# A change to a kernel

A Trainium2 kernel in raw Bass for eight cores. Each change is traced through the code before it is run; then its result is given, and at the end why.

## The inputs

From the reference program:

~~~python
kernel_name = 'mk_seq_preln_d1_jaxref_2048_523892'
def setup_inputs(seed: int = 0):
    np.random.seed(seed)
    _w = jnp.asarray
    def _L0_attn_setup():
        import jax, jax.numpy as jnp
        import numpy as np
        DIM = 2048
        N_HEAD = 16
        HEAD_DIM = DIM // N_HEAD
        key = jax.random.key(seed)
        k1, k2, k3 = jax.random.split(key, 3)
        B, N = (8, 4096)
        x = jax.random.normal(k1, (B, N, DIM), dtype=jnp.float32)
        w_qkv = jax.random.normal(k2, (3 * DIM, DIM), dtype=jnp.float32) * DIM ** (-0.5)
        w_proj = jax.random.normal(k3, (DIM, DIM), dtype=jnp.float32) * DIM ** (-0.5)
        return {'x': x, 'w_qkv': w_qkv, 'w_proj': w_proj}
    _L0_attn_in = _L0_attn_setup()
    def _L0_ffn_setup():
        import jax, jax.numpy as jnp
        import numpy as np
        LHS_BITS = 8
        RHS_BITS = 8
        def fake_quant(x, bits, axes):
            qmax = 2.0 ** (bits - 1) - 1.0
            amax = jnp.max(jnp.abs(x), axis=axes, keepdims=True)
            scale = jnp.where(amax > 0, amax / qmax, jnp.ones_like(amax))
            q = jnp.clip(jnp.round(x / scale), -qmax, qmax) * scale
            return x + jax.lax.stop_gradient(q - x)
        key = jax.random.key(seed)
        k1, k2, k3 = jax.random.split(key, 3)
        B, S, D, F = (4, 2048, 2048, 2048)
        x = jax.random.normal(k1, (B, S, D), dtype=jnp.float32)
        kernel = jax.random.normal(k2, (D, F), dtype=jnp.float32) * (1.0 / np.sqrt(D))
        bias = jax.random.normal(k3, (F,), dtype=jnp.float32) * 0.02
        return {'x': x, 'kernel': kernel, 'bias': bias}
    _L0_ffn_in = _L0_ffn_setup()
    _d = {
        "L0_attn_x": _L0_attn_in["x"],
        "L0_attn_w_qkv": _L0_attn_in["w_qkv"],
        "L0_attn_w_proj": _L0_attn_in["w_proj"],
        "L0_ffn_kernel": _L0_ffn_in["kernel"],
        "L0_ffn_bias": _L0_ffn_in["bias"],
    }
    _x0 = _d["L0_attn_x"]
    _d["L0_attn_x"] = jax.random.normal(jax.random.fold_in(jax.random.key(seed), 1), (1, 8192, 2048), dtype=_x0.dtype)
    del _x0
    return _d
~~~

## The kernel

This version passes the check below.

~~~python
import numpy as np
import ml_dtypes
import concourse.bass as bass
import concourse.mybir as mybir
from concourse.bass_utils import run_bass_kernel_spmd
BF = ml_dtypes.bfloat16
F32 = mybir.dt.float32
BF16 = mybir.dt.bfloat16
AF = mybir.ActivationFunctionType
ALU = mybir.AluOpType
AX = mybir.AxisListType
NL, D, H, HD, E = 1024, 2048, 16, 128, 6144
NT, NC, NE, NG = 8, 16, 48, 32
SCALE = float(HD) ** -0.5
EPS = 1e-5
GUARD = 1e-30
Q = 1.0 / 127.0
MAGIC = 12582912.0
NW = 6
HEADE = 4
TAILE = NW
PREP0, PREPN = 4, 4
JOBS = ([(e, 0) for e in range(HEADE)] + [(e, 1) for e in range(HEADE)]
        + [(e, h) for e in range(HEADE, NE - TAILE) for h in range(2)]
        + [(e, 0) for e in range(NE - TAILE, NE)]
        + [(e, 1) for e in range(NE - TAILE, NE)])
NJ = len(JOBS)
JIDX = {jb: j for j, jb in enumerate(JOBS)}
NQ = NJ - TAILE
P0 = TAILE
Y0 = P0 + 32
NS = Y0 + 32
YORD = ([(k, u) for u in range(4) for k in range(2)]
        + [(k, u) for k in range(2, NT) for u in range(4)])
YIDX = {ku: y for y, ku in enumerate(YORD)}
L0, LP = P0 + 5, 6
WP_WITH = {20: (0, 0), 23: (0, 1), 26: (1, 0), 29: (1, 1), 41: (0, 2), 42: (0, 3),
           43: (1, 2), 44: (1, 3), 45: (2, 0), 46: (2, 1), 47: (2, 2)}
SLOTB = (0, 1, 5)
def _qbank(j):
    if j >= NQ:
        return SLOTB[(j - NQ) % 3]
    return j % 5 if j < NQ - 10 else j % 3
QBANK = [_qbank(j) for j in range(NJ)]
QPREV = [max([i for i in range(j) if QBANK[i] == QBANK[j]], default=None)
         for j in range(NJ)]
def build_program():
    nc = bass.Bass("TRN2", target_bir_lowering=False)
    d_xatt = nc.dram_tensor("x_att", [NL, D], F32, kind="ExternalInput").ap()
    d_xres = nc.dram_tensor("x_res", [NL, D], F32, kind="ExternalInput").ap()
    d_wqkv = nc.dram_tensor("wqkv", [128 * NE, D], F32, kind="ExternalInput").ap()
    d_wp = nc.dram_tensor("wp", [512, 8192], F32, kind="ExternalInput").ap()
    d_wk = nc.dram_tensor("wk", [D, D], F32, kind="ExternalInput").ap()
    d_bias = nc.dram_tensor("bias", [1, D], F32, kind="ExternalInput").ap()
    d_ident = nc.dram_tensor("ident", [128, 128], BF16, kind="ExternalInput").ap()
    d_neg = nc.dram_tensor("neg", [128, 128], BF16, kind="ExternalInput").ap()
    d_out = nc.dram_tensor("out", [NL, D], F32, kind="ExternalOutput").ap()
    d_kq = nc.dram_tensor("kq_spill", [512, 8192], BF16).ap()
    d_bq = nc.dram_tensor("bq_spill", [1, D], F32).ap()
    BASE = 16640
    def A(name, shape, dt, offset):
        return nc.alloc_sbuf_tensor_at(name, shape, dt, offset=BASE + offset)
    aT = A("aT", [128, 16384], BF16, offset=0)
    qT = A("qT", [128, 16384], BF16, offset=32768)
    kT = A("kT", [128, 16384], BF16, offset=65536)
    vT = A("vT", [128, 16384], BF16, offset=98304)
    wpq = [A(f"wpq{u}", [128, 8192], BF16,
             offset=131072 + 16384 * u) for u in range(4)]
    wqb = [A(f"wqb{i}", [128, 2048], BF16, offset=180224 + 4096 * i)
           for i in range(NW)]
    Ebuf = [A(f"Ebuf{i}", [128, 512], BF16, offset=204800 + 1024 * i)
            for i in range(3)]
    aTT = [A(f"aTT{i}", [128, 512], BF16, offset=207872 + 1024 * i)
           for i in range(3)]
    zero = A("zero", [128, 128], BF16, offset=204800)
    ident = A("ident", [128, 128], BF16, offset=210944)
    neg = A("neg", [128, 128], BF16, offset=211200)
    cols = A("cols", [128, 312], F32, offset=211456)
    xbuf = [A(f"xbuf{t}", [128, 2048], F32,
              offset=(131072 + 8192 * t) if t < 6 else (65536 + 8192 * (t - 6)))
            for t in range(NT)]
    abuf = [A(f"abuf{i}", [128, 2048], BF16, offset=81920 + 4096 * i)
            for i in range(4)]
    wkf = [A(f"wkf{i}", [128, 2048], F32, offset=163840 + 8192 * i)
           for i in range(2)]
    kqr = [A(f"kqr{i}", [128, 2048], BF16, offset=155648 + 4096 * i)
           for i in range(2)]
    wkz = A("wkz", [128, 2048], F32, offset=139264)
    bia = A("bia", [128, 2048], F32, offset=65536)
    kM = A("kM", [128, 128], F32, offset=204800)
    kMT = A("kMT", [128, 128], F32, offset=205312)
    kE = A("kE", [128, 256], F32, offset=205824)
    kRow = [A(f"kRow{i}", [128, 256], F32, offset=206848 + 2048 * i)
            for i in range(2)]
    kSm = A("kSm", [128, 32], F32, offset=207872)
    sT = qT
    xqT = A("xqT", [128, 16384], BF16, offset=32768)
    xr = A("xr", [128, 16384], F32, offset=65536)
    kq = [A(f"kq{u}", [128, 8192], BF16,
            offset=16384 if u == 0 else 131072 + 16384 * (u - 1))
          for u in range(4)]
    V8 = [A(f"V8{i}", [128, 2048], BF16, offset=4096 * i) for i in range(2)]
    zb = A("zb", [128, 2048], F32, offset=8192)
    qx = A("qx", [128, 2048], BF16, offset=196608)
    bqb = A("bqb", [128, 2048], F32, offset=0)
    tt = [A(f"tt{i}", [128, 2048], F32,
            offset=180224 + 8192 * i if i < 2 else 200704) for i in range(3)]
    def cc(i, n=1):
        return cols[:, i:i + n]
    C_BN = [0, 24]
    C_BN2 = [48, 72]
    C_MV = [96 + 2 * t for t in range(8)]
    C_RS = [112 + t for t in range(8)]
    C_NB = [120 + t for t in range(8)]
    C_KA, C_KS, C_KR = 128, 129, 130
    C_NM = [164, 168]
    C_DEN = [180, 184]
    C_RD = [188, 192]
    C_MV2 = [196 + 2 * t for t in range(8)]
    C_NMU = [212 + t for t in range(8)]
    C_RS2 = [220 + t for t in range(8)]
    C_AM = [228 + t for t in range(8)]
    C_SC = [287 + t for t in range(8)]
    C_RR = [244 + t for t in range(8)]
    C_SX = [252 + t for t in range(8)]
    C_YM = [260, 262]
    C_SY = [268 + t for t in range(8)]
    C_RY = [276 + t for t in range(8)]
    C_EPS = 284
    C_NMG = 286
    pF = [nc.alloc_psum_tensor(f"pF{i}", [128, 512], F32) for i in range(6)]
    pH = [nc.alloc_psum_tensor(f"pH{i}", [128, 1024], BF16) for i in range(2)]
    sems, cnt = {}, {}
    def S_(name):
        if name not in sems:
            sems[name] = nc.semaphore(name).__enter__()
            cnt[name] = 0
        return sems[name]
    def inc(instr, name, k=1):
        h = S_(name)
        instr.then_inc(h, k)
        cnt[name] += k
        return (name, cnt[name])
    def wt(eng, handle):
        eng.wait_ge(S_(handle[0]), handle[1])
    def xr_half(b, h):
        c0 = 8192 * h + 1024 * b
        return xr[:, c0:c0 + 1024]
    def xr_quarter(b, u):
        c0 = 8192 * (u // 2) + 1024 * b + 512 * (u % 2)
        return xr[:, c0:c0 + 512]
    def xr_tile(b):
        return xr.rearrange("p (h b c) -> p b h c", h=2, b=8)[:, b, :, :]
    def halves(tile):
        return tile.rearrange("p (h c) -> p h c", h=2)
    def qkv_dst(e, h):
        T = (qT, kT, vT)[e // 16]
        return T.rearrange("p (x i t) -> p i x t", x=128, i=16, t=8)[
            :, e % 16, 64 * h:64 * h + 64, :]
    def qkv_src(j):
        return pF[QBANK[j]][:, :].rearrange("p (x t) -> p x t", x=64, t=8)
    def at_dst(t, hb):
        n0 = 128 * (t % 4)
        return aT.rearrange("p (h c n) -> p h c n", h=2, c=NC)[
            :, t // 4, 8 * hb:8 * hb + 8, n0:n0 + 128]
    def wait_job_evac(eng, j):
        if j % 2 == 0:
            eng.wait_ge(S_("qEvV"), j // 2 + 1)
        else:
            eng.wait_ge(S_("qEvS"), j // 2 + 1)
    with nc.Block() as blk:
        @blk.sync
        def _(sync):
            for t in range(NT):
                inc(sync.dma_start(xbuf[t][:, :],
                                   d_xatt[128 * t:128 * (t + 1), :]),
                    f"xL{t}", 16)
                if t == 0:
                    inc(sync.dma_start(ident[:, :], d_ident[:, :]), "cL", 16)
            inc(sync.dma_start(neg[:, :], d_neg[:, :]), "cN", 16)
            sync.wait_ge(S_("qMM"), 4)
            inc(sync.dma_start(wkf[0][:, :], d_wk[0:128, :]), "kL0", 16)
            inc(sync.dma_start(wkf[1][:, :], d_wk[128:256, :]), "kL1", 16)
            sync.wait_ge(S_("qMM"), 5)
            inc(sync.dma_start(bia[:, :], d_bias.partition_broadcast(128)),
                "bL", 16)
            sync.wait_ge(S_("bQ"), 1)
            inc(sync.dma_start(d_bq[:, :], bia[0:1, :]), "bSt", 16)
            for ft in range(NC):
                sync.wait_ge(S_("kZ"), ft + 1)
                if ft + 2 < NC:
                    inc(sync.dma_start(
                        wkf[ft % 2][:, :],
                        d_wk[128 * (ft + 2):128 * (ft + 3), :]),
                        f"kL{ft % 2}", 16)
                u, f4 = ft // 4, ft % 4
                sync.wait_ge(S_("kQ"), ft + 1)
                inc(sync.dma_start(
                    d_kq[128 * u:128 * (u + 1), 2048 * f4:2048 * (f4 + 1)],
                    kqr[ft % 2][:, :]), f"kSp{ft % 2}", 16)
            def v_transpose(b):
                if b == 0:
                    sync.wait_ge(S_("qEvV"), NQ // 2)
                    sync.wait_ge(S_("qEvS"), NQ // 2)
                elif b == 4:
                    sync.wait_ge(S_("qEvV"), NJ // 2)
                    sync.wait_ge(S_("qEvS"), NJ // 2)
                if b >= 2:
                    sync.wait_ge(S_("tO"), 4 * b - 4)
                inc(sync.dma_start_transpose(
                    V8[b % 2].rearrange("p (c n) -> p c n", c=NC),
                    vT[:, 2048 * b:2048 * (b + 1)]), f"vT{b}", 16)
            def e_transpose(g):
                sync.wait_ge(S_("vNm"), g + 1)
                if g >= 3:
                    sync.wait_ge(S_("tO"), g - 2)
                inc(sync.dma_start_transpose(
                    aTT[g % 3].rearrange("p (j n) -> p j n", j=4),
                    Ebuf[g % 3][:, :]), f"eT{g % 3}", 16)
            def l_transpose(b):
                sync.wait_ge(S_("lQ"), 2 * b + 2)
                inc(sync.dma_start_transpose(
                    xqT[:, 2048 * b:2048 * (b + 1)].rearrange(
                        "p (c n) -> p c n", c=NC), qx[:, :]), f"lT{b}", 16)
            def kq_load(u):
                if u == 0:
                    sync.wait_ge(S_("kSp0"), 128)
                    sync.wait_ge(S_("kSp1"), 128)
                    sync.wait_ge(S_("qMM"), NJ)
                else:
                    sync.wait_ge(S_("pMM"), 28 + u)
                inc(sync.dma_start(kq[u][:, :], d_kq[128 * u:128 * (u + 1), :]),
                    f"kqL{u}", 16)
            def out_store(k):
                sync.wait_ge(S_("yR"), k + 1)
                inc(sync.dma_start(
                    d_out[128 * k:128 * (k + 1), :].rearrange(
                        "p (h c) -> p h c", h=2), xr_tile(k)), "oS", 16)
            v_transpose(0)
            v_transpose(1)
            for g in range(NG):
                e_transpose(g)
                if g % 4 == 2 and 2 <= g // 4 + 1 < NT:
                    v_transpose(g // 4 + 1)
                if g == 8:
                    kq_load(0)
                if g in (17, 23, 29):
                    l_transpose((g - 17) // 6)
            sync.wait_ge(S_("tO"), NG)
            sync.wait_ge(S_("bSt"), 16)
            inc(sync.dma_start(bqb[:, :], d_bq.partition_broadcast(128)),
                "bqL", 16)
            kq_load(1)
            l_transpose(3)
            kq_load(2)
            kq_load(3)
            l_transpose(4)
            out_store(0)
            l_transpose(5)
            out_store(1)
            l_transpose(6)
            out_store(2)
            out_store(3)
            l_transpose(7)
            for k in range(4, NT - 1):
                out_store(k)
            k = NT - 1
            for i, u in enumerate((3, 0, 2, 1)):
                sync.wait_ge(S_("yRq"), i + 1)
                inc(sync.dma_start(
                    d_out[128 * k:128 * (k + 1), 512 * u:512 * (u + 1)],
                    xr_quarter(k, u)), "oS", 16)
            sync.wait_ge(S_("oS"), 16 * (NT + 3))
        @blk.gpsimd
        def _(g):
            def wq_load(e):
                inc(g.dma_start(wqb[e % NW][:, :],
                                d_wqkv[128 * e:128 * (e + 1), :]),
                    f"wL{e % NW}", 16)
            def wp_load(u, i):
                inc(g.dma_start(wpq[u][:, 2048 * i:2048 * (i + 1)],
                                d_wp[128 * u:128 * (u + 1),
                                     2048 * i:2048 * (i + 1)]),
                    f"wpL{u}", 16)
            for e in range(NE):
                if e < 5:
                    g.wait_ge(S_(f"xL{e + 2 if e else 1}"), 16)
                if e >= NW:
                    g.wait_ge(S_("qMM"), JIDX[(e - NW, 1)] + 1)
                wq_load(e)
                if e == 41:
                    g.wait_ge(S_("kSp0"), 128)
                    g.wait_ge(S_("kSp1"), 128)
                if e in WP_WITH:
                    wp_load(*WP_WITH[e])
            wp_load(2, 3)
            for i in range(4):
                g.wait_ge(S_("qMM"), JIDX[(NE - TAILE + i, 1)] + 1)
                wp_load(3, i)
        @blk.scalar
        def _(s):
            def norm(t):
                s.wait_ge(S_("aVar"), t + 1)
                h = inc(s.activation(cc(C_RS[t]), cc(C_MV[t] + 1), AF.Ln,
                                     bias=cc(C_EPS)), "sS")
                wt(s, h)
                h = inc(s.activation(cc(C_RS[t]), cc(C_RS[t]), AF.Exp,
                                     scale=-0.5), "sS")
                wt(s, h)
                s.wait_ge(S_("aMu"), t + 1)
                h = inc(s.mul(cc(C_NB[t]), cc(C_NB[t]), cc(C_RS[t])), "sS")
                wt(s, h)
                if t >= 4:
                    s.wait_ge(S_("aT"), 2 * (t - 3))
                inc(s.activation(abuf[t % 4][:, :], xbuf[t][:, :], AF.Identity,
                                 bias=cc(C_NB[t]), scale=cc(C_RS[t])), "aN")
            def at_evac(t):
                s.wait_ge(S_("aT"), 2 * t + 2)
                src = pH[1][:, :].rearrange("p (c n) -> p c n", c=8)
                inc(s.copy(at_dst(t, 1), src), "aEvS")
            def q_evac(j):
                e, h = JOBS[j]
                s.wait_ge(S_("qMM"), j + 1)
                if e == 16:
                    s.wait_ge(S_("bSt"), 16)
                if e < 16:
                    inc(s.activation(qkv_dst(e, h), qkv_src(j), AF.Copy,
                                     scale=SCALE), "qEvS")
                else:
                    inc(s.copy(qkv_dst(e, h), qkv_src(j)), "qEvS")
            def k_round(ft):
                s.wait_ge(S_("kSc"), ft + 1)
                if ft >= 1:
                    s.wait_ge(S_("kQ"), ft)
                inc(s.activation(wkz.rearrange("p (c n) -> p c n", c=NC),
                                 wkf[ft % 2].rearrange("p (n c) -> p c n", c=NC),
                                 AF.Copy, bias=MAGIC), "kZ")
            def exps(g):
                s.wait_ge(S_("vMx"), g + 1)
                if g >= 3:
                    s.wait_ge(S_(f"eT{g % 3}"), 16 * (g // 3))
                for j in range(4):
                    cs = slice(128 * j, 128 * (j + 1))
                    i = s.activation(Ebuf[g % 3][:, cs], pF[3 + g % 2][:, cs],
                                     AF.Exp, bias=cc(C_NM[g % 2] + j),
                                     accum_out=cc(C_DEN[g % 2] + j))
                inc(i, "sEx")
            def xres_load(b):
                s.wait_ge(S_("tS"), 4 * b + 4)
                s.wait_ge(S_(f"vT{b}"), 16)
                inc(s.dma_start(
                    xr_tile(b), d_xres[128 * b:128 * (b + 1), :].rearrange(
                        "p (h c) -> p h c", h=2)), f"xrL{b}", 16)
            def st_evac(g):
                s.wait_ge(S_("tO"), g + 1)
                inc(s.copy(sT[:, 512 * g:512 * (g + 1)], pF[2][:, :]), "sSt")
            def l_center(b, h):
                cs = slice(1024 * h, 1024 * (h + 1))
                if h == 0:
                    s.wait_ge(S_("lMu"), b + 1)
                    if b >= 1:
                        s.wait_ge(S_("lQ"), 2 * b)
                inc(s.activation(zb[:, cs], xr_half(b, h), AF.Identity,
                                 bias=cc(C_NMU[b])), "lC")
            def l_rstd(b):
                h = inc(s.activation(cc(C_RS2[b]), cc(C_MV2[b] + 1), AF.Ln,
                                     bias=cc(C_EPS)), "sS")
                wt(s, h)
                inc(s.activation(cc(C_RS2[b]), cc(C_RS2[b]), AF.Exp,
                                 scale=-0.5), "lRs")
            def l_round(b, h):
                cs = slice(1024 * h, 1024 * (h + 1))
                if h == 0:
                    s.wait_ge(S_("lR"), b + 1)
                inc(s.activation(zb[:, cs], zb[:, cs], AF.Copy,
                                 bias=MAGIC, scale=cc(C_RR[b])), "lZ")
            def y_round(k):
                s.wait_ge(S_("yS"), k + 1)
                h = inc(s.activation(tt[k % 3][:, :], tt[k % 3][:, :], AF.Copy,
                                     bias=MAGIC, scale=cc(C_RY[k])), "sS")
                wt(s, h)
                inc(s.activation(tt[k % 3][:, :], tt[k % 3][:, :], AF.Relu,
                                 bias=cc(C_NMG)), "yZ")
            s.wait_ge(S_("vNmg"), 1)
            s.wait_ge(S_("aVar0"), 1)
            inc(s.activation(cc(C_EPS + 1), cc(C_EPS), AF.Ln), "sS")
            norm(0)
            norm(1)
            at_evac(0)
            norm(2)
            at_evac(1)
            norm(3)
            at_evac(3)
            norm(4)
            norm(5)
            at_evac(4)
            q_evac(1)
            norm(6)
            at_evac(5)
            norm(7)
            at_evac(6)
            at_evac(7)
            for j in range(3, NQ):
                if j % 2 == 1:
                    q_evac(j)
                ft, ph = (j - PREP0) // PREPN, (j - PREP0) % PREPN
                if ph == 3 and 0 <= ft < NC:
                    k_round(ft)
            for sl in range(NS + 2):
                if sl >= 3 and sl - 3 < NG:
                    st_evac(sl - 3)
                if 1 <= sl <= TAILE and (NQ + sl - 1) % 2 == 1:
                    q_evac(NQ + sl - 1)
                if sl < NG:
                    exps(sl)
                if sl < NG and sl % 4 == 3:
                    xres_load(sl // 4)
                b, r = (sl - L0) // LP, (sl - L0) % LP
                if 0 <= b < NT:
                    if r < 2:
                        l_center(b, r)
                    if r == 0:
                        l_rstd(b)
                    if 3 <= r < 5:
                        l_round(b, r - 3)
                r = sl - Y0 - 5
                if r in (3, 4):
                    y_round(r - 3)
                if r >= 8 and r % 4 == 0 and r // 4 < NT - 1:
                    y_round(r // 4)
            k = NT - 1
            s.wait_ge(S_("yS"), NT)
            for u in range(2):
                cs = slice(512 * u, 512 * (u + 1))
                h = inc(s.activation(tt[k % 3][:, cs], tt[k % 3][:, cs], AF.Copy,
                                     bias=MAGIC, scale=cc(C_RY[k])), "sS")
                wt(s, h)
                inc(s.activation(tt[k % 3][:, cs], tt[k % 3][:, cs], AF.Relu,
                                 bias=cc(C_NMG)), "yQ")
        @blk.vector
        def _(v):
            def stats(t):
                v.wait_ge(S_(f"xL{t}"), 16)
                c0 = C_BN[t % 2]
                for q4 in range(4):
                    h = inc(v.bn_stats(cc(c0 + 6 * q4, 6),
                                       xbuf[t][:, 512 * q4:512 * (q4 + 1)]),
                            "vS")
                wt(v, h)
                h = inc(v.bn_aggr(cc(C_MV[t], 2), cc(c0, 24)), "aVar")
                wt(v, h)
                inc(v.tensor_scalar(cc(C_NB[t]), cc(C_MV[t]), -1.0, None,
                                    ALU.mult), "aMu")
            def at_evac(t, both=False):
                v.wait_ge(S_("aT"), 2 * t + 1)
                src = pH[0][:, :].rearrange("p (c n) -> p c n", c=8)
                inc(v.tensor_copy(at_dst(t, 0), src), "aEvV")
                if both:
                    v.wait_ge(S_("aT"), 2 * t + 2)
                    src = pH[1][:, :].rearrange("p (c n) -> p c n", c=8)
                    inc(v.tensor_copy(at_dst(t, 1), src), "aEvS")
            def q_evac(j):
                e, h = JOBS[j]
                v.wait_ge(S_("qMM"), j + 1)
                if e == 16:
                    v.wait_ge(S_("bSt"), 16)
                if e < 16:
                    inc(v.tensor_scalar(qkv_dst(e, h), qkv_src(j), SCALE, None,
                                        ALU.mult), "qEvV")
                else:
                    inc(v.tensor_copy(qkv_dst(e, h), qkv_src(j)), "qEvV")
            def scale_of(amax, sc, rc, name):
                h = inc(v.tensor_scalar(sc, amax, Q, GUARD, ALU.mult, ALU.max),
                        "vS")
                wt(v, h)
                return inc(v.reciprocal(rc, sc), name)
            def bias_quant():
                v.wait_ge(S_("bL"), 16)
                h = inc(v.reduce_max(cc(C_KA), bia[:, :], AX.X,
                                     apply_absolute_value=True), "vS")
                wt(v, h)
                h = scale_of(cc(C_KA), cc(C_KS), cc(C_KR), "vS")
                wt(v, h)
                h = inc(v.tensor_scalar(bia[:, :], bia[:, :],
                                        cc(C_KR), MAGIC, ALU.mult, ALU.add),
                        "vS")
                wt(v, h)
                inc(v.tensor_scalar(bia[:, :], bia[:, :], MAGIC,
                                    cc(C_KS), ALU.subtract, ALU.mult), "bQ")
            def k_scale(ft):
                v.wait_ge(S_(f"kL{ft % 2}"), 16 * (ft // 2 + 1))
                w3 = wkf[ft % 2].rearrange("p (n c) -> p n c", c=NC)
                h = inc(v.reduce_max(kM[:, :], w3, AX.X,
                                     apply_absolute_value=True), "vS")
                wt(v, h)
                h = inc(v.transpose(kMT[:, :], kM[:, :]), "vS")
                wt(v, h)
                h = inc(v.tensor_reduce(
                    kSm[:, 0:4], kMT.rearrange("p (j n) -> p j n", j=4), AX.X,
                    ALU.max), "vS")
                wt(v, h)
                for q in range(1, 4):
                    h = inc(v.tensor_copy(kSm[0:32, 4 * q:4 * q + 4],
                                          kSm[32 * q:32 * q + 32, 0:4]), "vS")
                wt(v, h)
                h = inc(v.tensor_reduce(
                    kSm[0:32, 16:20],
                    kSm[0:32, 0:16].rearrange("p (q j) -> p j q", q=4), AX.X,
                    ALU.max), "vS")
                wt(v, h)
                h = inc(v.tensor_scalar(kSm[0:32, 20:24], kSm[0:32, 16:20], Q,
                                        GUARD, ALU.mult, ALU.max), "vS")
                wt(v, h)
                h = inc(v.reciprocal(kSm[0:32, 24:28], kSm[0:32, 20:24]), "vS")
                wt(v, h)
                for q in range(1, 4):
                    h = inc(v.tensor_copy(kSm[32 * q:32 * q + 32, 20:28],
                                          kSm[0:32, 20:28]), "vS")
                wt(v, h)
                h = inc(v.tensor_copy(
                    kE.rearrange("p (j n) -> p j n", j=8),
                    kSm[:, 20:28].unsqueeze(2).broadcast_to([128, 8, 32])),
                    "vS")
                wt(v, h)
                return inc(v.transpose(kRow[ft % 2][:, :], kE[:, :]), "vS")
            def k_mult(ft, h):
                wt(v, h)
                w3 = wkf[ft % 2].rearrange("p (n c) -> p n c", c=NC)
                rb = kRow[ft % 2][:, 128:256].unsqueeze(2).broadcast_to([128, 128, NC])
                inc(v.tensor_tensor(w3, w3, rb, ALU.mult), "kSc")
            def k_quant(ft):
                v.wait_ge(S_("kZ"), ft + 1)
                if ft >= 2:
                    v.wait_ge(S_(f"kSp{ft % 2}"), 16 * (ft // 2))
                inc(v.scalar_tensor_tensor(
                    kqr[ft % 2].rearrange("p (c n) -> p c n", c=NC),
                    wkz.rearrange("p (c n) -> p c n", c=NC), MAGIC,
                    kRow[ft % 2][:, 0:128].unsqueeze(1).broadcast_to([128, NC, 128]),
                    ALU.subtract, ALU.mult), "kQ")
            def row_max(g):
                v.wait_ge(S_("tS"), g + 1)
                inc(v.tensor_reduce(
                    cc(C_NM[g % 2], 4),
                    pF[3 + g % 2].rearrange("p (j n) -> p j n", j=4), AX.X,
                    ALU.max, negate=True), "vMx")
            def a_norm(g):
                v.wait_ge(S_("sEx"), g + 1)
                h = inc(v.reciprocal(cc(C_RD[g % 2], 4), cc(C_DEN[g % 2], 4)),
                        "vS")
                wt(v, h)
                e3 = Ebuf[g % 3].rearrange("p (j n) -> p j n", j=4)
                rb = cc(C_RD[g % 2], 4).unsqueeze(2).broadcast_to([128, 4, 128])
                inc(v.tensor_tensor(e3, e3, rb, ALU.mult), "vNm")
            def p_evac(b, u):
                v.wait_ge(S_("pMM"), 4 * b + u + 1)
                if u == 0:
                    v.wait_ge(S_(f"xrL{b}"), 16)
                xq4 = xr_quarter(b, u)
                h = inc(v.tensor_tensor(xq4, pF[SLOTB[(P0 + 4 * b + u) % 3]][:, :], xq4,
                                        ALU.add), "pEv")
                wt(v, h)
                return inc(v.bn_stats(cc(C_BN2[b % 2] + 6 * u, 6), xq4), "vS")
            def l_mean(b, h):
                wt(v, h)
                h = inc(v.bn_aggr(cc(C_MV2[b], 2), cc(C_BN2[b % 2], 24)), "vS")
                wt(v, h)
                inc(v.tensor_scalar(cc(C_NMU[b]), cc(C_MV2[b]), -1.0, None,
                                    ALU.mult), "lMu")
            def l_max(b, h):
                cs = slice(1024 * h, 1024 * (h + 1))
                v.wait_ge(S_("lC"), 2 * b + h + 1)
                return inc(v.reduce_max(cc(C_AM[b] + 8 * h), zb[:, cs], AX.X,
                                        apply_absolute_value=True), "vS")
            def l_scale(b, h0, h1):
                wt(v, h0)
                wt(v, h1)
                h = inc(v.tensor_tensor(cc(C_AM[b]), cc(C_AM[b]),
                                        cc(C_AM[b] + 8), ALU.max), "vS")
                wt(v, h)
                scale_of(cc(C_AM[b]), cc(C_SC[b]), cc(C_RR[b]), "lR")
                v.wait_ge(S_("lRs"), b + 1)
                inc(v.tensor_tensor(cc(C_SX[b]), cc(C_SC[b]), cc(C_RS2[b]),
                                    ALU.mult), "lSx")
            def l_quant(b, h):
                cs = slice(1024 * h, 1024 * (h + 1))
                v.wait_ge(S_("lZ"), 2 * b + h + 1)
                if b >= 1 and h == 0:
                    v.wait_ge(S_(f"lT{b - 1}"), 16)
                inc(v.tensor_scalar(qx[:, cs], zb[:, cs], MAGIC, None,
                                    ALU.subtract), "lQ")
            def y_evac(k, u):
                y = YIDX[(k, u)]
                v.wait_ge(S_("yMM"), y + 1)
                if u == 0:
                    v.wait_ge(S_("lSx"), k + 1)
                if k == 0 and u == 0:
                    v.wait_ge(S_("bqL"), 16)
                cs = slice(512 * u, 512 * (u + 1))
                return inc(v.scalar_tensor_tensor(
                    tt[k % 3][:, cs], pF[y % 4][:, :], cc(C_SX[k]),
                    bqb[:, cs], ALU.mult, ALU.add), "yEv")
            def y_scale(k, h):
                wt(v, h)
                h = inc(v.reduce_max(cc(C_YM[k % 2]), tt[k % 3][:, :], AX.X),
                        "vS")
                wt(v, h)
                scale_of(cc(C_YM[k % 2]), cc(C_SY[k]), cc(C_RY[k]), "yS")
            def y_add(k):
                v.wait_ge(S_("yZ"), k + 1)
                inc(v.scalar_tensor_tensor(xr_tile(k), halves(tt[k % 3]),
                                           cc(C_SY[k]), xr_tile(k), ALU.mult,
                                           ALU.add), "yR")
            inc(v.memset(cc(C_EPS), EPS), "aVar0")
            inc(v.memset(cc(C_NMG), -MAGIC), "vNmg")
            inc(v.memset(zero[:, :], 0.0), "vZ")
            stats(0)
            stats(1)
            at_evac(0)
            stats(2)
            at_evac(1)
            stats(3)
            at_evac(2, both=True)
            stats(4)
            at_evac(3)
            stats(5)
            q_evac(0)
            at_evac(4)
            stats(6)
            stats(7)
            at_evac(5)
            q_evac(2)
            at_evac(6)
            at_evac(7)
            for j in range(4, NQ):
                if j % 2 == 0:
                    q_evac(j)
                if j == 6:
                    bias_quant()
                ft, ph = (j - PREP0) // PREPN, (j - PREP0) % PREPN
                if ph == 0 and 0 <= ft < NC:
                    h_ks = k_scale(ft)
                if ph == 1 and 1 <= ft <= NC:
                    k_quant(ft - 1)
                if ph == 2 and 0 <= ft < NC:
                    k_mult(ft, h_ks)
            for sl in range(NS + 1):
                if sl < NG:
                    row_max(sl)
                f = sl - 1
                if 0 <= f < TAILE and (NQ + f) % 2 == 0:
                    q_evac(NQ + f)
                if P0 <= f < Y0:
                    b, u = (f - P0) // 4, (f - P0) % 4
                    h_bn = p_evac(b, u)
                    if u == 3:
                        l_mean(b, h_bn)
                if Y0 <= f < NS - 1:
                    k, u = YORD[f - Y0]
                    h_ev = y_evac(k, u)
                    if u == 3 and k < NT - 1:
                        y_scale(k, h_ev)
                    if k == NT - 1 and u >= 1:
                        if u == 1:
                            wt(v, h_ev)
                            h_y0 = inc(v.reduce_max(
                                cc(C_YM[k % 2] + 1), tt[k % 3][:, 0:1024], AX.X),
                                "vS")
                        if u == 2:
                            wt(v, h_ev)
                            h_y1 = inc(v.reduce_max(
                                cc(C_YM[k % 2] + 2), tt[k % 3][:, 1024:1536],
                                AX.X), "vS")
                if sl < NG:
                    a_norm(sl)
                b, r = (sl - L0) // LP, (sl - L0) % LP
                if 0 <= b < NT:
                    if r == 1:
                        h_l0 = l_max(b, 0)
                    elif r == 2:
                        l_scale(b, h_l0, l_max(b, 1))
                    elif r >= 4:
                        l_quant(b, r - 4)
                r = sl - Y0 - 7
                if r in (3, 4):
                    y_add(r - 3)
                if r >= 8 and r % 4 == 0 and r // 4 < NT - 2:
                    y_add(r // 4)
                if sl == NS - 2:
                    y_add(NT - 2)
            k = NT - 1
            for h2 in range(2):
                v.wait_ge(S_("yMM"), 4 * NT + h2)
                cs = slice(1536 + 256 * h2, 1792 + 256 * h2)
                h_ev = inc(v.scalar_tensor_tensor(
                    tt[k % 3][:, cs], pF[3 + h2][:, 0:256], cc(C_SX[k]),
                    bqb[:, cs], ALU.mult, ALU.add), "yEv")
                wt(v, h_ev)
                h_y2 = inc(v.reduce_max(cc(C_YM[k % 2] + 3 + h2),
                                        tt[k % 3][:, cs], AX.X), "vS")
            wt(v, h_y2)
            h = inc(v.reduce_max(cc(C_YM[k % 2]), cc(C_YM[k % 2] + 1, 4), AX.X),
                    "vS")
            wt(v, h)
            wt(v, scale_of(cc(C_YM[k % 2]), cc(C_SY[k]), cc(C_RY[k]), "yS"))
            for u in (3, 0, 2, 1):
                cs = slice(512 * u, 512 * (u + 1))
                tu = tt[k % 3][:, cs]
                if u >= 2:
                    h = inc(v.tensor_scalar(tu, tu, cc(C_RY[k]), MAGIC, ALU.mult,
                                            ALU.add), "vS")
                    wt(v, h)
                    h = inc(v.tensor_scalar(tu, tu, MAGIC, MAGIC, ALU.max,
                                            ALU.subtract), "vS")
                    wt(v, h)
                else:
                    v.wait_ge(S_("yQ"), u + 1)
                xq4 = xr_quarter(k, u)
                inc(v.scalar_tensor_tensor(xq4, tu, cc(C_SY[k]), xq4, ALU.mult,
                                           ALU.add), "yRq")
        @blk.tensor
        def _(tn):
            def a_transpose(t):
                tn.wait_ge(S_("aN"), t + 1)
                for hb in range(2):
                    if t >= 1:
                        tn.wait_ge(S_("aEvV" if hb == 0 else "aEvS"), t)
                    for j in range(8):
                        c = 8 * hb + j
                        tr = tn.transpose(pH[hb][:, 128 * j:128 * (j + 1)],
                                          abuf[t % 4][:, 128 * c:128 * (c + 1)],
                                          ident[:, :])
                    inc(tr, "aT")
            def q_part(j, c0, c1):
                e, h = JOBS[j]
                if c0 == 0:
                    if h == 0:
                        tn.wait_ge(S_(f"wL{e % NW}"), 16 * (e // NW + 1))
                    if QPREV[j] is not None:
                        wait_job_evac(tn, QPREV[j])
                for c in range(c0, c1):
                    mm = tn.matmul(pF[QBANK[j]][:, :],
                                   wqb[e % NW][:, 128 * c:128 * (c + 1)],
                                   aT[:, 8192 * h + 512 * c:
                                      8192 * h + 512 * (c + 1)],
                                   start=(c == 0), stop=(c == NC - 1))
                if c1 == NC:
                    inc(mm, "qMM")
            def q_tiles(j, t0, t1, a=0, b=NC):
                e, h = JOBS[j]
                tn.wait_ge(S_(f"wL{e % NW}"), 16)
                if t0 == 0 and QPREV[j] is not None:
                    wait_job_evac(tn, QPREV[j])
                tn.wait_ge(S_("aEvV"), 4 * h + t1)
                tn.wait_ge(S_("aEvS"), 4 * h + t1)
                for c in range(a, b):
                    c0 = 8192 * h + 512 * c
                    mm = tn.matmul(pF[QBANK[j]][:, 128 * t0:128 * t1],
                                   wqb[e % NW][:, 128 * c:128 * (c + 1)],
                                   aT[:, c0 + 128 * t0:c0 + 128 * t1],
                                   start=(c == 0), stop=(c == NC - 1))
                if t1 == 4 and b == NC:
                    inc(mm, "qMM")
            def scores(g):
                if g == 0:
                    tn.wait_ge(S_("cN"), 16)
                if g == 0:
                    tn.wait_ge(S_("qEvV"), NQ // 2)
                    tn.wait_ge(S_("qEvS"), NQ // 2)
                if g == 16:
                    tn.wait_ge(S_("qEvV"), NJ // 2)
                    tn.wait_ge(S_("qEvS"), NJ // 2)
                if g >= 2:
                    tn.wait_ge(S_("sEx"), g - 1)
                for j in range(4):
                    out = pF[3 + g % 2][:, 128 * j:128 * (j + 1)]
                    c0 = 512 * g + 128 * j
                    tn.matmul(out, ident[:, :], neg[:, :], start=True, stop=False)
                    mm = tn.matmul(out, qT[:, c0:c0 + 128], kT[:, c0:c0 + 128],
                                   start=False, stop=True)
                inc(mm, "tS")
            def av(g):
                tn.wait_ge(S_(f"eT{g % 3}"), 16 * (g // 3 + 1))
                if g % 4 == 0:
                    tn.wait_ge(S_(f"vT{g // 4}"), 16)
                if g >= 1:
                    tn.wait_ge(S_("sSt"), g)
                for j in range(4):
                    cs = slice(128 * j, 128 * (j + 1))
                    c0 = 512 * (g % 4) + 128 * j
                    mm = tn.matmul(pF[2][:, cs],
                                   V8[(g // 4) % 2][:, c0:c0 + 128],
                                   aTT[g % 3][:, cs], start=True, stop=True)
                inc(mm, "tO")
            def p_part(b, u, c0, c1):
                f = P0 + 4 * b + u
                if c0 == 0:
                    if u == 0:
                        tn.wait_ge(S_("sSt"), 4 * b + 3)
                    if b == 0:
                        tn.wait_ge(S_(f"wpL{u}"), 64)
                    if f - 3 < P0:
                        wait_job_evac(tn, NQ + f - 3)
                    else:
                        tn.wait_ge(S_("pEv"), f - 3 - P0 + 1)
                for m in range(c0, c1):
                    if u == 0 and m == 12:
                        tn.wait_ge(S_("sSt"), 4 * b + 4)
                    mm = tn.matmul(pF[SLOTB[f % 3]][:, :],
                                   sT[:, 2048 * b + 128 * m:
                                      2048 * b + 128 * (m + 1)],
                                   wpq[u][:, 512 * m:512 * (m + 1)],
                                   start=(m == 0), stop=(m == NC - 1))
                if c1 == NC:
                    inc(mm, "pMM")
            def y_part(k, u, c0, c1):
                y = YIDX[(k, u)]
                if c0 == 0:
                    if u == 0:
                        tn.wait_ge(S_(f"lT{k}"), 16)
                    if k == 0:
                        tn.wait_ge(S_(f"kqL{u}"), 16)
                    if y == 0:
                        tn.wait_ge(S_("pEv"), 32)
                        tn.wait_ge(S_("sSt"), NG)
                        tn.wait_ge(S_("sEx"), NG)
                    if y >= 4:
                        tn.wait_ge(S_("yEv"), y - 3)
                w = kq[u].rearrange("p (f c n) -> p c f n", f=4, c=NC, n=128)
                for c in range(c0, c1):
                    mm = tn.matmul(pF[y % 4][:, :],
                                   xqT[:, 2048 * k + 128 * c:
                                       2048 * k + 128 * (c + 1)],
                                   w[:, c, :, :],
                                   start=(c == 0), stop=(c == NC - 1))
                if c1 == NC:
                    inc(mm, "yMM")
            def y_last():
                k, u = NT - 1, 3
                w = kq[u].rearrange("p (f c n) -> p c f n", f=4, c=NC, n=128)
                for h in range(2):
                    if h == 0:
                        tn.wait_ge(S_("yEv"), 4 * NT - 4)
                    else:
                        tn.wait_ge(S_("sEx"), NG)
                    for c in range(NC):
                        mm = tn.matmul(pF[3 + h][:, 0:256],
                                       xqT[:, 2048 * k + 128 * c:
                                           2048 * k + 128 * (c + 1)],
                                       w[:, c, 2 * h:2 * h + 2, :],
                                       start=(c == 0), stop=(c == NC - 1))
                    inc(mm, "yMM")
            def warm(n):
                for i in range(n):
                    tn.matmul(pF[5][:, 0:128], zero[:, :],
                              zero[:, :], start=True, stop=True)
            tn.wait_ge(S_("vZ"), 1)
            warm(144)
            tn.wait_ge(S_("cL"), 16)
            for t in range(3):
                a_transpose(t)
                warm(32 if t < 2 else 12)
            q_tiles(0, 0, 3, 0, 12)
            a_transpose(3)
            q_tiles(0, 0, 3, 12, NC)
            q_tiles(0, 3, 4)
            for j in range(1, 4):
                q_part(j, 0, NC)
                a_transpose(3 + j)
            a_transpose(7)
            q_tiles(4, 0, 3)
            q_tiles(4, 3, 4)
            for j in range(5, NQ):
                q_part(j, 0, NC)
            for sl in range(NS):
                if sl < NG:
                    scores(sl)
                for half in range(2):
                    c0, c1 = 8 * half, 8 * half + 8
                    if sl < P0:
                        q_part(NQ + sl, c0, c1)
                    elif sl < Y0:
                        p_part((sl - P0) // 4, (sl - P0) % 4, c0, c1)
                    elif sl < NS - 1:
                        y_part(*YORD[sl - Y0], c0, c1)
                    elif half == 0:
                        y_last()
                    if half == 1 and 2 <= sl <= NG + 1:
                        av(sl - 2)
    return nc
_CACHE = {}
def _host_inputs(L0_attn_x, L0_attn_w_qkv, L0_attn_w_proj, L0_ffn_kernel,
                 L0_ffn_bias):
    x = np.ascontiguousarray(np.asarray(L0_attn_x, dtype=np.float32)[0])
    Wqkv = np.asarray(L0_attn_w_qkv, dtype=np.float32)
    Wqkv = np.ascontiguousarray(
        Wqkv.reshape(NE, 128, NC, 128).transpose(0, 3, 2, 1)).reshape(128 * NE, D)
    Wp = np.asarray(L0_attn_w_proj, dtype=np.float32).reshape(4, 512, NC, 128)
    Wp = np.ascontiguousarray(Wp.transpose(0, 3, 2, 1)).reshape(512, 8192)
    Wk = np.asarray(L0_ffn_kernel, dtype=np.float32).reshape(NC, 128, NC, 128)
    Wk = np.ascontiguousarray(Wk.transpose(2, 1, 3, 0)).reshape(D, D)
    biasr = np.ascontiguousarray(
        np.asarray(L0_ffn_bias, dtype=np.float32).reshape(1, D))
    ident = np.eye(128, dtype=np.float32).astype(BF)
    m = np.full((128, 128), -1e30, dtype=np.float32)
    for t in range(8):
        m[t::8, t::8] = 0.0
    neg = m.astype(BF)
    a8 = np.arange(8)
    a16 = np.arange(16)
    toks = (128 * a8[:, None, None] + a16[None, :, None]
            + 16 * a8[None, None, :]).reshape(-1)
    in_maps, rows_all = [], []
    for k in range(8):
        rows = (a16[None, :, None] * 512 + 64 * k + 8 * a8[:, None, None]
                + a8[None, None, :]).reshape(-1)
        rows_all.append(rows)
        in_maps.append({
            "x_att": np.ascontiguousarray(x[1024 * k + toks]),
            "x_res": np.ascontiguousarray(x[rows]),
            "wqkv": Wqkv, "wp": Wp, "wk": Wk, "bias": biasr,
            "ident": ident, "neg": neg,
        })
    return in_maps, rows_all
def kernel(L0_attn_x, L0_attn_w_qkv, L0_attn_w_proj, L0_ffn_kernel, L0_ffn_bias):
    in_maps, rows_all = _host_inputs(L0_attn_x, L0_attn_w_qkv, L0_attn_w_proj,
                                     L0_ffn_kernel, L0_ffn_bias)
    if "p" not in _CACHE:
        _CACHE["p"] = build_program()
    res = run_bass_kernel_spmd(_CACHE["p"], in_maps, core_ids=list(range(8)))
    out = np.empty((1, 8192, 2048), dtype=np.float32)
    for k in range(8):
        out[0, rows_all[k]] = res.results[k]["out"]
    return out
~~~

## The check

Each version is built for the chip and then run in the instruction-level simulator with its race detector on. The run must end, and the outputs must be finite and agree with the reference within bounds. A version can fail by a data race, a semaphore race, a deadlock, NaN or inf, wrong values, a read of memory that it has not written, or a refusal by the build. The simulator fills memory that was never written with NaN and refuses most reads of bytes that still belong to an earlier tile.

## Change 1, to the kernel above

~~~diff
--- before.py
+++ after.py
@@ -178,7 +178,7 @@
                 if t == 0:
                     inc(sync.dma_start(ident[:, :], d_ident[:, :]), "cL", 16)
             inc(sync.dma_start(neg[:, :], d_neg[:, :]), "cN", 16)
-            sync.wait_ge(S_("qMM"), 4)
+            sync.wait_ge(S_("aN"), 7)
             inc(sync.dma_start(wkf[0][:, :], d_wk[0:128, :]), "kL0", 16)
             inc(sync.dma_start(wkf[1][:, :], d_wk[128:256, :]), "kL1", 16)
             sync.wait_ge(S_("qMM"), 5)
@@ -284,7 +284,7 @@
                     f"wpL{u}", 16)
             for e in range(NE):
                 if e < 5:
-                    g.wait_ge(S_(f"xL{e + 2 if e else 1}"), 16)
+                    g.wait_ge(S_(f"xL{(1, 2, 3, 4, 6)[e]}"), 16)
                 if e >= NW:
                     g.wait_ge(S_("qMM"), JIDX[(e - NW, 1)] + 1)
                 wq_load(e)
@@ -389,17 +389,11 @@
             at_evac(0)
             norm(2)
             at_evac(1)
-            norm(3)
-            at_evac(3)
-            norm(4)
-            norm(5)
-            at_evac(4)
-            q_evac(1)
-            norm(6)
-            at_evac(5)
-            norm(7)
-            at_evac(6)
-            at_evac(7)
+            for t in range(3, NT):
+                norm(t)
+                at_evac(t)
+                if t == 4:
+                    q_evac(1)
             for j in range(3, NQ):
                 if j % 2 == 1:
                     q_evac(j)
@@ -622,13 +616,13 @@
             at_evac(2, both=True)
             stats(4)
             at_evac(3)
-            stats(5)
             q_evac(0)
             at_evac(4)
+            stats(5)
+            q_evac(2)
             stats(6)
+            at_evac(5)
             stats(7)
-            at_evac(5)
-            q_evac(2)
             at_evac(6)
             at_evac(7)
             for j in range(4, NQ):
@@ -863,13 +857,16 @@
             a_transpose(3)
             q_tiles(0, 0, 3, 12, NC)
             q_tiles(0, 3, 4)
-            for j in range(1, 4):
-                q_part(j, 0, NC)
-                a_transpose(3 + j)
-            a_transpose(7)
-            q_tiles(4, 0, 3)
-            q_tiles(4, 3, 4)
-            for j in range(5, NQ):
+            q_part(1, 0, NC)
+            a_transpose(4)
+            q_part(2, 0, NC)
+            q_part(3, 0, NC)
+            for t in range(4):
+                for e in range(HEADE):
+                    q_tiles(HEADE + e, t, t + 1)
+                    if e == 1 and t < 3:
+                        a_transpose(5 + t)
+            for j in range(2 * HEADE, NQ):
                 q_part(j, 0, NC)
             for sl in range(NS):
                 if sl < NG:
~~~

### Trace

1. The hunks in order.
 - Sync: the wait before the two `wkf` loads changes from `qMM` ≥ 4 to `aN` ≥ 7. It touches `wkf[0]`, `wkf[1]` and the `xbuf` bytes beneath them.
 - GpSimd: for e = 0..4 the waited `xL` indices become 1, 2, 3, 4, 6 (formerly 1, 3, 4, 5, 6).
 - Scalar: a loop runs `norm(t)`, `at_evac(t)` for t = 3..7, with `q_evac(1)` after t = 4.
 - Vector: `stats(5..7)`, `q_evac(2)` and `at_evac(5)` are reordered.
 - Tensor: jobs 4..7 run as 128-column tiles interleaved over four PSUM banks, with `a_transpose(5..7)` between them. `a_transpose(4)` follows job 1, and jobs 2 and 3 come after it.

2. Sync hunk, bytes. `wkf[0]` spans offsets 163840..172032 and `wkf[1]` 172032..180224. `xbuf[4]` starts at 131072 + 32768 = 163840 and `xbuf[5]` at 172032, so each load lands exactly on one of them. Are all readers finished at `aN` = 7? The readers are `norm(4)`, `norm(5)` and the `bn_stats` of `stats(4)`, `stats(5)`. `aN` rises once per norm on ScalarE, which the Trainium skill describes as a strict FIFO, so the seventh increment belongs to `norm(6)`. Each norm first waits `aVar` ≥ t + 1. Vector increments `aVar` on `bn_aggr`, after `wt(v, h)` on the last `bn_stats`. Reads by both engines therefore precede the loads, and the `xL4`, `xL5` writes precede the stats that waited on them.

3. Next load: `bia` at 65536..73728 covers `xbuf[6]`. Its readers are `stats(6)` and `norm(6)`. The sync queue has already passed `aN` ≥ 7, and also waits `qMM` ≥ 5. Job 4 now completes on its tile t = 3, which waits `aEvV` ≥ 8 and `aEvS` ≥ 8. Both conditions cover the reads.

4. GpSimd hunk. `wqb[0..4]` lies from 180224 up, clear of every `xbuf` (the first six end at 180224, the last two lie in 65536..81920). The `xL` waits only pace these loads, so no data depends on them. All five names are incremented by 16 by sync without any prior wait.
 The reload of slot 0 by e = 6 waits `qMM` ≥ JIDX[(0,1)] + 1 = 5, and e = 7 waits 6. Do these values still mean that jobs 4 and 5 have read their weights? `q_tiles` increments `qMM` only at `t1 == 4 and b == NC`, and the tiles with t = 3 come in the order 4, 5, 6, 7. The Trainium skill states that matmuls complete in program order, so count 5 means job 4 has read `wqb[0]` for all four tiles, and 6..8 follow for jobs 5..7. No slot is overwritten early.

5. Tensor hunk, banks. `QBANK` gives job 4 bank 4, job 5 bank 0, job 6 bank 1, job 7 bank 2. Job 4 has no previous user (`warm` uses `pF[5]`). At t0 = 0, job 5 waits for job 0 (`qEvV` ≥ 1), job 6 for job 1 (`qEvS` ≥ 1), job 7 for job 2 (`qEvV` ≥ 2). Later tiles reuse the job's own bank, so need no new wait.
 Does `start=(c == 0)` of tile t = 1 destroy tile t = 0? The Trainium skill states that the start flag clears written-bits over the whole 2 KiB bank, and not data. Tile (4, 0) has finished c = 0..15 before tile (4, 1) starts, so nothing still needs its bits. The groups open in turn lie in different banks. Each column block is thus complete when the evacuation reads it.

6. Operands of those tiles. With h = 1, tile t reads `aT` columns 8192 + 512c + 128t, for all c. `at_dst(4 + t, hb)` writes just that block, hb 0 on `aEvV` and hb 1 on `aEvS`. The waits are `4 * h + t1` = 5, 6, 7, 8 on both, matching `at_evac(4..7)`. The third `aEvS` increment comes from vector through `both=True`; scalar's fourth needs `aT` ≥ 8, hence `a_transpose(3)`, which waited `aEvS` ≥ 3. The two engines cannot swap increments. Jobs 2 and 3 use h = 0, already covered by `q_tiles(0, 3, 4)` waiting for 4 on both.

7. Does the new order deadlock? First trips: tensor runs T3, needing `norm(3)` (after `stats(3)`), `aEvV` ≥ 3 and `aEvS` ≥ 3. Scalar then passes `at_evac(3)` with `aT` = 8; vector passes `stats(4)`, `at_evac(3)`. Job 0 finishes (`qMM` = 1), job 1 finishes (2). T4 needs `aN` ≥ 5: scalar's `norm(4)` follows `at_evac(3)` and needs only `stats(4)` and `aT` ≥ 2. Vector does `q_evac(0)` at `qMM` 1, then `at_evac(4)` at `aT` 9; scalar does `at_evac(4)` at `aT` 10, `q_evac(1)` at `qMM` 2.

8. Middle trips. Vector goes on to `stats(5)` and to `q_evac(2)` at `qMM` ≥ 3, which job 2 supplies without new evacuations. Tensor runs tiles (4, 0), (5, 0), then T5, whose `aN` ≥ 6 needs `norm(5)`, after `stats(5)`. Tile (7, 0) needs `q_evac(2)`, which stands before `at_evac(5)` in vector's order. Then vector's `stats(6)` and `at_evac(5)` run at `aT` ≥ 11, and scalar's `at_evac(5)` at 12. Tile t = 1 passes with 6. T6 needs `norm(6)`, which has `stats(6)`.

9. Last trips. `stats(7)` precedes vector's `at_evac(6)` at `aT` ≥ 13; scalar's `at_evac(6)` needs 14. Tile t = 2 passes with 7, T7 needs `norm(7)` after `stats(7)`, and the last evacuations bring both counts to 8. Jobs 4..7 then raise `qMM` to 8. Every wait points to something already reachable, so no cycle remains.

10. Coverage. Vector evacuates 0 and 2, then even jobs from 4; scalar evacuates 1, then odd jobs from 3. Tensor continues at `2 * HEADE` = 8, so jobs 0..89 each run once. Job 8 uses bank 3 and waits for job 3 (`qEvS` ≥ 2), and job 9 bank 4 after job 4 (`qEvV` ≥ 3). Counts match the formulas in `wait_job_evac`.

11. Reused scratch. `abuf[t % 4]` is protected by `aT` ≥ 2(t − 3): for `norm(7)` that is 8, T3 done. `pH` reuse waits `aEvV`, `aEvS` ≥ t inside `a_transpose`, so no transpose meets a reader in its bank. `C_BN[t % 2]`: `stats(7)` overwrites columns of `stats(5)`, whose `bn_aggr` was waited on through `aVar`. `zero` shares bytes with `kM`, but `k_scale(0)` follows `q_evac(4)` at `qMM` ≥ 5, after all warm matmuls.

12. Weighing. No fault was met. The riskiest new access is the `wkf` load over `xbuf[4]` and `xbuf[5]`, released earlier than before; `sync.wait_ge(S_("aN"), 7)` closes it together with each norm's `aVar` wait. The tiled accumulation closes because each column group ends before its bank restarts. The forecast is a pass.

Verdict before the run: it passes the check (chance of passing: 95 in 100).

### Result

The version passed the check. It also gave the right result on a Trainium2 chip.

## Why change 1 passed

A near version failed with a data race:

~~~text
RaceCondition: Single-core race (core 0)
WRITE(wkf1_80) without proper synchronization with prior op READ(xbuf5_72) which is Activation instruction #30, but this WRITE is only synchronized with Activation instructions through #24. The current op is SDMA packets on HWDGE queue of SP (qSPDynamicHW) engines 0,1,2,3,4,5,6,7,8,9,10,11,12,13,14,15 (#11 on engine 0).
Prior Instruction I-539 : ACT Activation out=[dt.bfloat16@abuf1_76_set:[[2048, 128], [1, 2048]]] in=[dt.float32@xbuf5_72_set:[[2048, 128], [1, 2048]], dt.float32@cols_66_set+125:[[312, 128], [1, 1]], dt.float32@cols_66_set+117:[[312, 128], [1, 1]], 0] func=ActivationFunctionType.Identity  update:S[aN]++1
[cut]
~~~

From that version to this one:

~~~diff
--- before.py
+++ after.py
@@ -179,5 +179,5 @@
                     inc(sync.dma_start(ident[:, :], d_ident[:, :]), "cL", 16)
             inc(sync.dma_start(neg[:, :], d_neg[:, :]), "cN", 16)
-            sync.wait_ge(S_("qMM"), 4)
+            sync.wait_ge(S_("aN"), 7)
             inc(sync.dma_start(wkf[0][:, :], d_wk[0:128, :]), "kL0", 16)
             inc(sync.dma_start(wkf[1][:, :], d_wk[128:256, :]), "kL1", 16)
~~~

The riskiest place is the load of `wkf[1]`, whose bytes 172032 to 180224 are those of `xbuf[5]`, still read by `norm(5)`. `sync.wait_ge(S_("aN"), 7)` keeps it right: ScalarE issues its norms in order and each raises `aN` once, so seven includes `norm(5)`. Every norm also waited on `aVar`, which covers the `bn_stats` reads.

The near version kept `qMM` ≥ 4. Its message names that pair: WRITE of `wkf1_80` against READ of `xbuf5_72` by Activation #30, the instruction with `update:S[aN]++1`, while the write is ordered only through #24. In the kernel before the change, `q_part(3, 0, NC)` came after `a_transpose(5)`, which waits `aN` ≥ 6, so `qMM` = 4 implied `norm(5)`. In the new order only `a_transpose(4)` (`aN` ≥ 5) precedes it; that covers `xbuf[4]` but not `xbuf[5]`.

The deciding rule, from the code's addresses and the message, is that the DMA needs a wait implying the last read of those bytes. The tiled jobs hold because each column block finishes c = 0..15 before its bank restarts; by the Trainium skill the start flag clears bits, not data.

The trace in hindsight. Step 2 decided it: it found the overlap and closed it with `aN` = 7.

Step 12 is false in "released earlier than before". The old wait implied job 3 and six norms. The new one needs `norm(6)`, which follows scalar's `at_evac(5)` at `aT` ≥ 12; that needs `a_transpose(5)`, which tensor issues after job 3 and tiles (4, 0), (5, 0). The release is therefore bound to more work, not less.

The other counts recompute as written. The run settles that the order of steps 7 to 9 ends and that steps 5 and 6 give right values. The trace did not say why `qMM` ≥ 4 no longer suffices.

To carry over. When matmul jobs are moved ahead of the transposes they used to follow, recheck every DMA gated on the matmul count: list which earlier reads of its destination bytes that count still implies.
